# Layer 1 scheduling: placement of the softmax steps among the PE products, and the Vector engine's order of bank evacuations and weighing

A Trainium2 kernel in raw Bass, reviewed for correctness before it was run.

## The reference

~~~python
import numpy as np
import jax
import jax.numpy as jnp
def _softmax(x, axis=-1):
    return jax.nn.softmax(x, axis=axis)
def _gelu(x):
    return jax.nn.gelu(x, approximate=True)
def _silu(x):
    return jax.nn.silu(x)
def _sigmoid(x):
    return jax.nn.sigmoid(x)
def _layernorm(x, axis=-1, eps=1e-5):
    m = jnp.mean(x, axis=axis, keepdims=True)
    v = jnp.var(x, axis=axis, keepdims=True)
    return (x - m) / jnp.sqrt(v + eps)
def _scatter_add(tgt, idx, src, axis=0):
    return tgt.at[idx].add(src)
def _segment_sum(src, seg, n):
    return jax.ops.segment_sum(src, seg, n)
kernel_name = 'mk_conv_preact_d2_conv_nchw768_32eb48'
def setup_inputs(seed: int = 0):
    np.random.seed(seed)
    _w = jnp.asarray
    def _rec_inputs():
        import jax
        import jax.numpy as jnp
        _gk = jax.random.key(seed)
        x = -0.0001538 + 1 * jax.random.normal(jax.random.fold_in(_gk, 1), (2, 768, 64, 64), jnp.float32)
        return x
    x = _rec_inputs()
    def _L0_conv_setup():
        import jax, jax.numpy as jnp
        import numpy as np
        B, DM, H, W = (2, 768, 64, 64)
        EXPAND, DSTATE, DCONV = (2, 4, 3)
        DI = DM * EXPAND
        R = DM // 16
        key = jax.random.key(seed)
        ks = jax.random.split(key, 8)
        s = 0.02
        dt = jnp.exp(jax.random.uniform(ks[5], (1, DI)) * (np.log(0.1) - np.log(0.001)) + np.log(0.001))
        dt = jnp.clip(dt, 0.0001)
        inv_dt = dt + jnp.log(-jnp.expm1(-dt))
        A_log = jnp.log(jnp.arange(1, DSTATE + 1, dtype=jnp.float32))
        A_log = jnp.broadcast_to(A_log[None, None, :], (1, DI, DSTATE))
        return {'hidden_states': jax.random.normal(ks[0], (B, DM, H, W), jnp.float32), 'in_proj_w': jax.random.normal(ks[1], (DI, DM), jnp.float32) * s, 'conv_w': jax.random.normal(ks[2], (DI, 1, DCONV, DCONV), jnp.float32) * s, 'conv_b': jnp.zeros((DI,), jnp.float32), 'x_proj_w': jax.random.normal(ks[3], (R + 2 * DSTATE, DI), jnp.float32) * s, 'dt_w': jax.random.uniform(ks[4], (1, DI, R), jnp.float32, -R ** (-0.5), R ** (-0.5)), 'dt_b': inv_dt, 'A_log': A_log, 'D_param': jnp.ones((1, DI), jnp.float32), 'ln_g': jnp.ones((DI,), jnp.float32), 'ln_b': jnp.zeros((DI,), jnp.float32), 'out_proj_w': jax.random.normal(ks[6], (DM, DI), jnp.float32) * s}
    _L0_conv_all = _L0_conv_setup()
    _L0_conv_in = {k: v for k, v in _L0_conv_all.items() if k in ('in_proj_w', 'conv_w', 'conv_b', 'x_proj_w', 'dt_w', 'dt_b', 'A_log', 'D_param', 'ln_g', 'ln_b', 'out_proj_w', )}
    del _L0_conv_all
    def _L1_conv_setup():
        import jax, jax.numpy as jnp
        import numpy as np
        HEADS = 12
        key = jax.random.key(seed)
        k1, k2, k3 = jax.random.split(key, 3)
        B, C, H, W = (16, 768, 64, 64)
        x = jax.random.normal(k1, (B, C, H, W), dtype=jnp.float32)
        W_qkv = jax.random.normal(k2, (C, C), dtype=jnp.float32) * 0.02
        W_out = jax.random.normal(k3, (C, C), dtype=jnp.float32) * 0.02
        temp = jnp.ones((HEADS, 1), dtype=jnp.float32)
        return {'x': x, 'W_qkv': W_qkv, 'W_out': W_out, 'temp': temp}
    _L1_conv_all = _L1_conv_setup()
    _L1_conv_in = {k: v for k, v in _L1_conv_all.items() if k in ('W_qkv', 'W_out', 'temp', )}
    del _L1_conv_all
    return {
        "x": x,
        "L0_conv_in_proj_w": _L0_conv_in["in_proj_w"],
        "L0_conv_conv_w": _L0_conv_in["conv_w"],
        "L0_conv_conv_b": _L0_conv_in["conv_b"],
        "L0_conv_x_proj_w": _L0_conv_in["x_proj_w"],
        "L0_conv_dt_w": _L0_conv_in["dt_w"],
        "L0_conv_dt_b": _L0_conv_in["dt_b"],
        "L0_conv_A_log": _L0_conv_in["A_log"],
        "L0_conv_D_param": _L0_conv_in["D_param"],
        "L0_conv_ln_g": _L0_conv_in["ln_g"],
        "L0_conv_ln_b": _L0_conv_in["ln_b"],
        "L0_conv_out_proj_w": _L0_conv_in["out_proj_w"],
        "L1_conv_W_qkv": _L1_conv_in["W_qkv"],
        "L1_conv_W_out": _L1_conv_in["W_out"],
        "L1_conv_temp": _L1_conv_in["temp"],
    }
def reference(x, L0_conv_in_proj_w, L0_conv_conv_w, L0_conv_conv_b, L0_conv_x_proj_w, L0_conv_dt_w, L0_conv_dt_b, L0_conv_A_log, L0_conv_D_param, L0_conv_ln_g, L0_conv_ln_b, L0_conv_out_proj_w, L1_conv_W_qkv, L1_conv_W_out, L1_conv_temp):
    import jax
    import jax.numpy as jnp
    def _L0_conv_ref(hidden_states, in_proj_w, conv_w, conv_b, x_proj_w, dt_w, dt_b, A_log, D_param, ln_g, ln_b, out_proj_w):
        import jax, jax.numpy as jnp
        import numpy as np
        B, DM, H, W = (2, 768, 64, 64)
        EXPAND, DSTATE, DCONV = (2, 4, 3)
        DI = DM * EXPAND
        R = DM // 16
        b, dm, h, w = hidden_states.shape
        L = h * w
        hs = jnp.transpose(hidden_states, (0, 2, 3, 1))
        x = hs @ in_proj_w.T
        xs = jnp.transpose(x, (0, 3, 1, 2))
        pad = (DCONV - 1) // 2
        xs = jax.lax.conv_general_dilated(xs, conv_w, (1, 1), ((pad, pad), (pad, pad)), feature_group_count=xs.shape[1], dimension_numbers=('NCHW', 'OIHW', 'NCHW')) + conv_b[None, :, None, None]
        xs = xs * jax.nn.sigmoid(xs)
        xs_seq = jnp.transpose(xs, (0, 2, 3, 1)).reshape(b, L, -1)
        x_dbl = xs_seq @ x_proj_w.T
        dt, Bs, Cs = jnp.split(x_dbl, [R, R + DSTATE], axis=-1)
        delta = jnp.einsum('blr,dr->bdl', dt, dt_w[0])
        delta = jax.nn.softplus(delta + dt_b[0][None, :, None])
        u = jnp.transpose(xs_seq, (0, 2, 1))
        A = -jnp.exp(A_log[0])
        dA = jnp.exp(delta[..., None] * A[None, :, None, :])
        dBu = (delta * u)[..., None] * Bs[:, None, :, :]
        def comb(e1, e2):
            a1, x1 = e1
            a2, x2 = e2
            return (a2 * a1, a2 * x1 + x2)
        _, states = jax.lax.associative_scan(comb, (dA, dBu), axis=2)
        y = jnp.einsum('bdln,bln->bdl', states, Cs) + D_param[0][None, :, None] * u
        y = jnp.transpose(y, (0, 2, 1))
        mu = y.mean(-1, keepdims=True)
        var = y.var(-1, keepdims=True)
        y = (y - mu) * jax.lax.rsqrt(var + 1e-05) * ln_g + ln_b
        y = y.reshape(b, h, w, -1)
        out = y @ out_proj_w.T
        return jnp.transpose(out, (0, 3, 1, 2))
    def _L1_conv_ref(x, W_qkv, W_out, temp):
        import jax, jax.numpy as jnp
        import numpy as np
        HEADS = 12
        B, C, H, W = x.shape
        N = H * W
        d = C // HEADS
        x3 = jnp.transpose(x, (0, 2, 3, 1)).reshape(B, N, C)
        w = (x3 @ W_qkv.T).reshape(B, N, HEADS, d).transpose(0, 2, 1, 3)
        norm = jnp.sqrt(jnp.sum(w * w, axis=2, keepdims=True))
        w_normed = w / jnp.maximum(norm, 1e-12)
        w_sq = w_normed ** 2
        logits = jnp.sum(w_sq, axis=-1) * temp
        Pi = jax.nn.softmax(logits, axis=1)
        Pi_n = Pi / (jnp.sum(Pi, axis=-1, keepdims=True) + 1e-08)
        dots = jnp.einsum('bhn,bhnd->bhd', Pi_n, w ** 2)[:, :, None, :]
        attn = 1.0 / (1.0 + dots)
        out = -(w * Pi[..., None]) * attn
        out = out.transpose(0, 2, 1, 3).reshape(B, N, C)
        out = out @ W_out.T
        return out.reshape(B, H, W, C).transpose(0, 3, 1, 2)
    def _gn(v, G=32, eps=1e-5):
        B_, C_, H_, W_ = v.shape
        g = v.reshape(B_, G, C_ // G, H_, W_)
        m = jnp.mean(g, axis=(2, 3, 4), keepdims=True)
        s = jnp.var(g, axis=(2, 3, 4), keepdims=True)
        return ((g - m) / jnp.sqrt(s + eps)).reshape(v.shape)
    def _ln_c(v, eps=1e-6):
        m = jnp.mean(v, axis=1, keepdims=True)
        s = jnp.var(v, axis=1, keepdims=True)
        return (v - m) / jnp.sqrt(s + eps)
    def _ln_t(v, eps=1e-5):
        m = jnp.mean(v, axis=-1, keepdims=True)
        s = jnp.var(v, axis=-1, keepdims=True)
        return (v - m) / jnp.sqrt(s + eps)
    def _to_tokens(v):
        B_, C_, H_, W_ = v.shape
        return v.reshape(B_, C_, H_ * W_).transpose(0, 2, 1)
    def _from_tokens(t, like):
        B_, C_, H_, W_ = like.shape
        return t.transpose(0, 2, 1).reshape(B_, C_, H_, W_)
    x = x + _L0_conv_ref(_gn(x), L0_conv_in_proj_w, L0_conv_conv_w, L0_conv_conv_b, L0_conv_x_proj_w, L0_conv_dt_w, L0_conv_dt_b, L0_conv_A_log, L0_conv_D_param, L0_conv_ln_g, L0_conv_ln_b, L0_conv_out_proj_w)
    x = x + _L1_conv_ref(_gn(x), L1_conv_W_qkv, L1_conv_W_out, L1_conv_temp)
    return x
_drawn_inputs = setup_inputs
def setup_inputs(seed=0):
    import zlib
    import numpy as np
    out = dict(_drawn_inputs(seed))
    spreads = {'L0_conv_conv_b': (0.0, 0.1),
     'L0_conv_D_param': (1.0, 0.2),
     'L0_conv_ln_g': (1.0, 0.2),
     'L0_conv_ln_b': (0.0, 0.1),
     'L1_conv_temp': (1.0, 0.6)}
    factors = {'L0_conv_x_proj_w': 8.0,
     'L0_conv_dt_w': 8.0,
     'L0_conv_dt_b': 8.0,
     'L0_conv_A_log': 8.0,
     'L1_conv_W_qkv': 3.797,
     'L1_conv_W_out': 3.797}
    for name, (base, spread) in spreads.items():
        noise = np.random.default_rng([zlib.crc32(name.encode()), seed]).standard_normal(out[name].shape)
        drawn = base * np.exp(spread * noise) if base else spread * noise
        out[name] = jnp.asarray(drawn.astype(out[name].dtype))
    for name, factor in factors.items():
        out[name] = (out[name] * factor).astype(out[name].dtype)
    return out
~~~

## The kernel before

This version passed the check below.

Parts that the change does not touch are left out, as marked.

~~~python
from contextlib import ExitStack
import concourse.bass as bass
from concourse import mybir
from concourse.alu_op_type import AluOpType as ALU
F32 = mybir.dt.float32
F32R = mybir.dt.float32r
ACT = mybir.ActivationFunctionType
AX = mybir.AxisListType
P = 128
EXPSET = "natural_log_exp_and_others"
SPSET = "softplus"
SILUSET = "silu_and_others"
def wait(eng, sem, value):
    if value > 0:
        eng.wait_ge(sem, value)
def mean_var(vec, v, nc, s, sums, squares, n, own, tmp, shift_scale, shift_bias):
    m, q, r, d = (tmp[:, i:i + 1] for i in range(8, 12))
    nc.vector.reduce_sum(m, sums, AX.X).then_inc(s, 1)
    nc.vector.reduce_sum(q, squares, AX.X).then_inc(s, 1)
    nc.vector.reciprocal(r, shift_scale).then_inc(s, 1)
    vec.wait_ge(s, v + 3)
    nc.vector.tensor_scalar(own[:, 0:1], m, 1.0 / n, None, ALU.mult).then_inc(s, 1)
# ... lines 23 to 32 left out
MV = 10
# ... lines 34 to 73 left out
GN_V, GN_P, GN_A = 11, 2, 2
def build(nc, x, win, wout, xpw, dtw, cw, cols, alog, wqkv, wo2, temp, quad_d, pick_d, sel_d, selb_d,
          ident_d, out):
    B, C, H, W = x.shape
    T = H * W
    ROWS = 8
    N = ROWS * W
    CPB = H // ROWS
    NCH = B * CPB
    XT = C // P
    K = win.shape[0]
    NT = NCH * K
    R = dtw.shape[0]
    NS = 4
    PW = W + 2
    XTR = x.rearrange("b (p t) h w -> b p t (h w)", t=XT)
    OUTR = out.rearrange("b (p t) h w -> b p t (h w)", t=XT)
    x1_d = nc.dram_tensor("x1_scratch", [B, P, XT, T], F32).ap()
    woc_d = nc.dram_tensor("wout_scratch", [XT, P, K, P], F32).ap()
    bc_d = nc.dram_tensor("bc_scratch", [NCH, 2 * NS, N], F32).ap()
    q_d = nc.dram_tensor("q_scratch", [B, XT, CPB, P, N], F32).ap()
    with ExitStack() as keep:
        def sbk(name, shape):
            return keep.enter_context(nc.sbuf_tensor(name, shape, F32))
# ... lines 98 to 105 left out
        with nc.sbuf_tensor("rings_e", [P, 2 * XT * C], F32) as both_e:
            pass
        w_split = keep.enter_context(nc.sbuf_tensor("w_split", [P, 2 * XT * C], F32R))
        with nc.sbuf_tensor("rings_f", [P, 20 * N], F32) as both_f:
            pass
        x_split = keep.enter_context(nc.sbuf_tensor("x_split", [P, 20 * N], F32R))
        first = {n: keep.enter_context(nc.semaphore("t_" + n)) for n in "gv gp ga mv wh wl xn hi lo".split()}
        first["wq"] = [keep.enter_context(nc.semaphore(f"t_wq{m}")) for m in range(XT)]
        first["xl"] = [keep.enter_context(nc.semaphore(f"t_xl{n}")) for n in range(10)]
# ... lines 115 to 119 left out
        shared = dict(B=B, C=C, T=T, N=N, ROWS=ROWS, W=W, CPB=CPB, NCH=NCH, XT=XT, K=K, NT=NT, R=R, NS=NS, PW=PW,
                      XTR=XTR, OUTR=OUTR, x1_d=x1_d, woc_d=woc_d, bc_d=bc_d, q_d=q_d, quad=quad, gsc=gsc, gbi=gbi,
# ... lines 122 to 127 left out
def layer0(nc, g):
# ... lines 129 to 133 left out
    DI = K * P
    with ExitStack() as ctx:
        def sb(name, shape):
            return ctx.enter_context(nc.sbuf_tensor(name, shape, F32))
# ... lines 138 to 151 left out
        NB = T // 512
        NW, NO, NV, NX, NG, ND = 3, 2, 3, 2, 3, 5
        NU = 3 * K + 4
        HALF = K // 2
        UU, EE, FF = g["both_u"], g["both_e"], g["both_f"]
        first, x_first, w_first = g["first"], g["x_first"], g["w_first"]
        WX = g["w_split"].rearrange("p (m t h q) -> p m t h q", m=XT, t=XT, h=2)
        XH = g["x_split"].rearrange("p (s h n) -> p s h n", h=2, n=N)
        WV = sb("win_v", [P, NW * XT * P + NV * (ROWS + 2) * PW])
        WR = WV[:, 0:NW * XT * P].rearrange("p (s t q) -> p s t q", s=NW, t=XT)
        OR = FF[:, 16 * N:16 * N + NO * HALF * P].rearrange("p (s k q) -> p s k q", s=NO, k=HALF)
        VS = WV[:, NW * XT * P:].rearrange("p (s r w) -> p s r w", s=NV, r=ROWS + 2)
        HA = sb("halo", [P, K, 2, W])
        UY = UU[:, 0:NU * N].rearrange("p (s n) -> p s n", n=N)
        BC = FF[:, 0:2 * NS * N].rearrange("p (s n) -> p s n", n=N)
        BB, CB = BC[:, 0:NS, :], BC[:, NS:2 * NS, :]
        XN = UU[:, NU * N:NU * N + XT * (N + W)].rearrange("p (t n) -> p t n", t=XT)
        XR = FF[:, 10 * N:12 * N].rearrange("p (s n) -> p s n", s=NX)
        G = EE[:, 0:NG * NS * N].rearrange("p (g s n) -> p g s n", g=NG, s=NS)
        DL = EE[:, 12 * N:17 * N].rearrange("p (s n) -> p s n", n=N)
        DU = EE[:, 17 * N:18 * N]
        SQ = FF[:, 12 * N:14 * N].rearrange("p (s n) -> p s n", n=N)
        LS = UU[:, 47 * N:48 * N]
        CT = FF[:, 8 * N:10 * N].rearrange("p (s n) -> p s n", s=2)
        RS = FF[:, 14 * N:15 * N]
        XD = FF[:, 15 * N:16 * N]
        JK = ctx.enter_context(nc.sbuf_tensor("sq_out", [P, N], mybir.dt.bfloat16))
        ST = sb("state", [P, K, NS])
        def ps(name, shape):
            return ctx.enter_context(nc.psum_tensor(name, shape, F32))
# ... lines 182 to 184 left out
        def sem(name):
            return ctx.enter_context(nc.semaphore(name))
# ... lines 187 to 201 left out
        L_CONV, S_SP, L_CH, L_SCAN, L_Y, L_SQ = 2, 15, 16, 17, 18, 19
        NSP = 4
        S_XP, S_LN, S_OP = (12, 13, 14), 31, 31
        S_OV = S_OP + 2
        CL = NCH - 1
        CE = CL - 1
        S_E = S_OP + K * CE
        HE = 2 * XT * CE
        OE = XT * CE
        ORDER_E = (2, 0, 1, 3, 4, 5)
        EARLY_E = {S_E - 6: (0, 0, 4), S_E - 5: (1, 0, 4), S_E - 4: (0, 4, 8), S_E - 3: (1, 4, 8), S_E - 1: (0, 8, 12),
                   S_E + 1: (1, 8, 12)}
        LAST = {S_E + 5: (((2, 3), 0, 6),), S_E + 6: (((4,), 0, 7),), S_E + 7: (((0,), 0, 8),), S_E + 8: (((1,), 0, 9),),
# ... lines 215 to 218 left out
        SLOTS = K * CL + S_LN + 3
# ... lines 220 to 223 left out
        WT = UY[:, 18:36, :].rearrange("p c n -> p (c n)").rearrange("p (k m) -> p k m", k=K)
        WSTORE = woc_d.rearrange("m p k q -> p k m q")
        MEANS = XR[:, :, 0:H2]
        XRAW = G[:].rearrange("p g s n -> p (g s) n")
# ... lines 228 to 233 left out
        PAR = 16 * (len(params) + 1)
        WIN = 16
        WST = WIN + 16 * K
        SET_X, SET_L, SET_F, SET_B = 1, 8, 9, 10
        PM = 2
        def scaled(c):
            return XT * min(c + 1, 2) + XT // 2 * max(c - 1, 0) + joints(c)
        WOA = XN[:].rearrange("p t n -> p (t n)")[:, 0:2 * K * P].rearrange("p (m k q) -> p m k q", m=2, k=K)
        WOB = WV[:, 0:2 * K * P].rearrange("p (m k q) -> p m k q", m=2, k=K)
# ... lines 243 to 248 left out
        PE_TAPS = ((0, 0), (1, 1), (2, 1), (2, 2))
# ... lines 250 to 255 left out
        BUILT = {2: 24, 3: 25, 4: 26, 5: 27, 8: 16, 9: 17, 10: 18, 11: 19, 12: 20, 13: 21, 17: 22, 18: 23}
# ... lines 257 to 264 left out
        PAIRS = {0: (0,), 2: (2,), 4: (4,), 6: (6,), 8: (8, 10)}
# ... lines 266 to 287 left out
        NPIECE = CPB * XT
        NBH = NB // 2
        AHEAD = 17
        LOADED = {16: 0, 17: 0, 18: 1, 19: 1, 20: 2, 21: 3, 22: 4, 23: 5}
# ... lines 292 to 328 left out
        TAPS = [(dy, dx) for dy in range(3) for dx in range(3) if (dy, dx) not in ((1, 1), (2, 1), (2, 2))]
# ... lines 330 to 354 left out
        with nc.Block() as block:
# ... lines 356 to 485 left out
            def _(pe):
# ... lines 487 to 513 left out
                def in_proj(i, fold_of, pair_of, S):
                    c, j = divmod(i, K)
                    lo, hi = cols_of(c)
                    pe.wait_ge(s_win[i % NW], 16 * (i // NW + 1))
                    if joint(c) or c > 0 and j > 0:
                        pe.wait_ge(s_xn, scaled(c))
                    wait(pe, s_vev, same_bank(i) + 1)
# ... lines 521 to 733 left out
            def _(act):
# ... lines 735 to 908 left out
                for S in range(SLOTS):
# ... lines 910 to 973 left out
                    pairs = pairs_at(S)
                    if len(pairs) == 1 and (S % 4 == 1 or S < S_SP):
                        nc.scalar.preload_act_table_set(SPSET)
                        softplus(pairs[0])
# ... lines 978 to 1300 left out
def layer1(nc, g):
# ... lines 1302 to 1305 left out
    NH = 12
    TB = N // P
    NXH, NSQ, NJ, NRX, NXS = 10, 4, 3, 4, 3
    UC = B * CPB
    UNITS = 2 * UC
    with ExitStack() as ctx:
        def sb(name, shape, dtype=F32):
            return ctx.enter_context(nc.sbuf_tensor(name, shape, dtype))
        WX = g["w_split"].rearrange("p (m t h q) -> p m t h q", m=XT, t=XT, h=2)
        XH = g["x_split"].rearrange("p (s h n) -> p s h n", h=2, n=N)
        WW = g["both_u"].rearrange("p (t n) -> p t n", t=XT)
        SQ = sb("w_sq", [P, NSQ, N])
        JK = sb("q_ring", [P, NJ, N])
        RX = sb("x1_ring", [P, NRX, N])
        LT = sb("logits_t", [P, N])
        PT = sb("pi_t", [P, N], F32R)
# ... lines 1322 to 1334 left out
        WR = RX[:].rearrange("p s n -> p (s n)")[:, 0:2 * C].rearrange("p (s q o) -> p s q o", s=2, q=XT)
        SB0 = SQ[:].rearrange("p s n -> p (s n)")[:, 0:C]
        banks = ctx.enter_context(nc.psum_tensor("banks", [P, 8, N], F32))
        p_pb, p_lt, p_pt = banks[:, 3:5, :], banks[:, 5, :], banks[:, 6, :]
        p_lg, p_sh, p_sm = banks[:, 7, 0:TB * NH], banks[:, 7, 64:64 + XT], banks[:, 7, 128:130]
        def sem(name):
            return ctx.enter_context(nc.semaphore(name))
# ... lines 1342 to 1354 left out
        NM, NN, NF = 3, 4, 6
# ... lines 1356 to 1384 left out
        with nc.Block() as block:
# ... lines 1386 to 1436 left out
                        load_tile(u + 1, q)
                    load_x1(u, 2)
                    load_x1(u, 3)
                    if u == UNITS - 1:
                        store_last(0)
                        store_last(1)
                    if u == UC - 1:
                        for m in range(XT):
                            load_wo(m)
                    load_x1(u, 4)
                    load_x1(u, 5)
                    load_tile(u + 1, 4)
                    load_tile(u + 1, 5)
                    load_x1(u + 1, 0)
                    load_x1(u + 1, 1)
                for m in range(2, XT):
                    store_last(m)
                for n in range(NRX):
                    sp.wait_ge(s_os[n], 16 * ((XT * (UC - 1) - n + NRX - 1) // NRX))
                    sp.wait_ge(s_ob[n], 16 * (2 if (n - 2) % NRX < 2 else 1))
            @block.gpsimd
            def _(pool):
                nc.gpsimd.memset(SB0, 0.0).then_inc(s_zero, 1)
                nc.gpsimd.memset(fsel[:], 0.0).then_inc(s_zero, 1)
                nc.gpsimd.memset(lsel[:], 0.0).then_inc(s_zero, 1)
                nc.gpsimd.memset(pi[:], 0.0).then_inc(s_zero, 1)
                def store_q(cc, t):
                    n = XT * cc + t
                    pool.wait_ge(s_q, n + 1)
                    nc.gpsimd.dma_start(q_d[cc // CPB, t, cc % CPB], JK[:, n % NJ, :]).then_inc(s_qs[n % NJ], 16)
                def store_out(u, m):
                    if not is_c(u):
                        return
                    b, k = bk(u)
                    r = XT * (u - UC) + m
                    pool.wait_ge(s_ev, XT * u + m + 1)
                    nc.gpsimd.dma_start(OUTR[b, :, m, k * N:(k + 1) * N], RX[:, r % NRX, :])\
                      .then_inc(s_os[r % NRX], 16)
                for u in range(UNITS):
                    store_out(u - 1, 4)
                    store_out(u - 1, 5)
                    if u == UNITS - 1:
                        continue
                    cc = soft(u)
                    if cc is None:
                        for m in range(4):
                            store_out(u, m)
                    elif cc % CPB == 0:
                        store_out(u, 0)
                        store_out(u, 1)
                        store_q(cc, 0)
                        store_q(cc, 1)
                        store_out(u, 2)
                        store_q(cc, 2)
                        store_q(cc, 3)
                        store_out(u, 3)
                        store_q(cc, 4)
                        store_q(cc, 5)
                    else:
                        for m in range(3):
                            store_q(cc, 2 * m)
                            store_q(cc, 2 * m + 1)
                            store_out(u, m)
                        store_out(u, 3)
            @block.tensor
            def _(pe):
                def logits(cc, tiles):
                    for t in tiles:
                        n = XT * cc + t
                        pe.wait_ge(s_w2, n + 1)
                        pe.wait_ge(s_lsel, cc // CPB + 1)
                        wait(pe, s_lt, cc)
                        last = nc.tensor.matmul(p_lt[32 * (t % 4):32 * (t % 4) + 32, :], lsel[:, t, :],
                                                SQ[:, n % NSQ, :], start=(t < 4), stop=(t >= 2),
                                                tile_position=(0, 32 * (t % 4)))
                    last.then_inc(s_lgp, len(tiles) // 2)
                def logits_by_token(cc):
                    pe.wait_ge(s_lt, cc + 1)
                    wait(pe, s_lz, cc)
                    for tb in range(TB):
                        last = nc.tensor.matmul(p_lg[:, tb * NH:(tb + 1) * NH], LT[:, tb * P:(tb + 1) * P], fsel[:],
                                                start=True, stop=True)
                    last.then_inc(s_tl, 1)
                def pi_by_head(cc):
                    pe.wait_ge(s_pi, 2 * (cc + 1))
                    wait(pe, s_pl, cc)
                    wait(pe, s_sum, cc)
                    for tb in range(TB):
                        last = nc.tensor.transpose(p_pt[0:64, tb * P:(tb + 1) * P], pi[:, tb, :], ident[:])
                    last.then_inc(s_tp, 1)
                def broadcast(cc, t):
                    n = XT * cc + t
                    pe.wait_ge(s_pl, cc + 1)
                    wait(pe, s_q, n - 1)
                    nc.tensor.matmul(p_pb[:, n % 2, :], selb[:, t * P:(t + 1) * P], PT[:],
                                     start=True, stop=True).then_inc(s_pb, 1)
                def sum_by_channel(b):
                    pe.wait_ge(s_sh, b + 1)
                    for t in range(XT):
                        last = nc.tensor.matmul(p_sh[:, t:t + 1], f32(selb[0:NH, t * P:(t + 1) * P]),
                                                sh[:, b, CPB:CPB + 1], start=True, stop=True)
                    last.then_inc(s_sp, 1)
                FIRST = {CPB: ((0, 5), (1, 2), (1, 4), (2, 1), (2, 5), (3, 1), (3, 3), (3, 5), (4, 1)),
                         UC: ((1, 3), (2, 1), (2, 4), (3, 1), (3, 3), (3, 5), (4, 0), (4, 2), (4, 4))}
                def between(u, m, q):
                    cc = soft(u)
                    if u == 1 and (m, q) in ((0, 3), (1, 1)):
                        first_step = q == 3
                        pe.wait_ge(s_gv, GN_V + (1 if first_step else 5))
                        nc.tensor.matmul(p_sm[:, 0:1] if first_step else p_sm[:, 1:2], quad[:],
                                         gtmp[:, 0:1] if first_step else gtmp[:, 2:3], start=True, stop=True)\
                          .then_inc(s_gp, 1)
                    if cc is None:
                        return
                    k = cc % CPB
                    at = (m, q)
                    if k == 0:
                        place = FIRST[u].index(at) if at in FIRST[u] else None
                        if place == 0:
                            logits(cc, (0, 1, 2, 3))
                        if place == 1:
                            logits(cc, (4, 5))
                        if place == 2:
                            logits_by_token(cc)
                        if place == 3:
                            pi_by_head(cc)
                        if place == 4:
                            broadcast(cc, 0)
                            broadcast(cc, 1)
                        if place in (5, 6, 7, 8):
                            broadcast(cc, place - 3)
                        if at == (3, 5):
                            logits(cc + 1, (0, 1, 2, 3))
                        if at == (4, 3):
                            logits(cc + 1, (4, 5))
                        if at == (4, 5):
                            logits_by_token(cc + 1)
                        return
                    more = k < CPB - 1
                    if k == 1 and at == (0, 3):
                        pi_by_head(cc)
                    if at == (0, 5):
                        broadcast(cc, 0)
                        broadcast(cc, 1)
                    if at == (1, 5):
                        broadcast(cc, 2)
                        broadcast(cc, 3)
                        if more:
                            logits(cc + 1, (0, 1, 2, 3))
                    if at == (2, 5):
                        broadcast(cc, 4)
                        broadcast(cc, 5)
                    if at == (3, 5):
                        if more:
                            logits(cc + 1, (4, 5))
                        else:
                            sum_by_channel(cc // CPB)
                    if at == (4, 2) and more:
                        logits_by_token(cc + 1)
                    if at == (4, 5) and more:
                        pi_by_head(cc + 1)
                def products(u, ms):
                    for q in range(XT):
                        h = XT * u + q
                        for m in ms:
                            if q == 0:
                                if u == 0:
                                    pe.wait_ge(s_wl, m + 1)
                                if u == UC:
                                    pe.wait_ge(s_ol, m + 1)
                                wait(pe, s_ev, XT * u + m - 2)
                            if m == 0:
                                pe.wait_ge(s_lo, h + 1)
                            nc.tensor.matmul(bank(m), WX[:, m, q, 0, :], hi(h), start=(q == 0), stop=False)
                            nc.tensor.matmul(bank(m), WX[:, m, q, 0, :], lo(h), start=False, stop=False)
                            last = nc.tensor.matmul(bank(m), WX[:, m, q, 1, :], hi(h), start=False,
                                                    stop=(q == XT - 1))
                            if q == XT - 1:
                                last.then_inc(s_acc, 1)
                        if ms[-1] == XT - 1 and q < XT - 1:
                            last.then_inc(s_mm, 1)
                        between(u, ms[0], q)
                for u in range(UNITS):
                    if u == CPB:
                        pe.wait_ge(s_par, 16 * 9)
                    for m in range(4):
                        products(u, (m,))
                    if u < UNITS - 1:
                        products(u, (4, 5))
                    else:
                        products(u, (4,))
                        products(u, (5,))
            @block.scalar
            def _(act):
                def split_wo(m):
                    act.wait_ge(s_wor[m % 2], 16 * (m // 2 + 1))
                    act.wait_ge(s_acc, XT * (UC - 1) + m + 1)
                    nc.scalar.activation(WX[:, m, :, 0, :], WR[:, m % 2], ACT.Copy).then_inc(s_oh, 1)
                def prepare(u, q):
                    if u >= UNITS:
                        return
                    h = XT * u + q
                    b, k = bk(u)
                    act.wait_ge(s_xl[h % NXH], 16 * (h // NXH + 1))
                    if is_c(u):
                        act.wait_ge(s_fin, NF * (b + 1))
                        nc.scalar.activation(hi(h), raw(h), ACT.Copy,
# ... lines 1644 to 1774 left out
            def _(vec):
# ... lines 1776 to 1779 left out
                def rest(u, q):
# ... lines 1781 to 1783 left out
                    b, k = bk(u)
                    vec.wait_ge(s_hi, h + 1)
                    if is_c(u):
                        nc.vector.scalar_tensor_tensor(lo(h), raw(h), small[:, b, 5, q:q + 1], f32(hi(h)),
                                                       ALU.mult, ALU.subtract).then_inc(s_lo, 1)
                    else:
                        nc.vector.tensor_sub(lo(h), raw(h), f32(hi(h))).then_inc(s_lo, 1)
                def take(u, m):
                    if u < 0:
                        return
                    n = XT * u + m
                    vec.wait_ge(s_acc, n + 1)
                    if is_c(u):
                        r = n - XT * UC
                        vec.wait_ge(s_rx[r % NRX], 16 * (r // NRX + 1))
                        o = RX[:, r % NRX, :]
                        nc.vector.tensor_tensor(o, o, bank(m), ALU.add).then_inc(s_ev, 1)
                    else:
                        if u >= CPB:
                            vec.wait_ge(s_dn, n - XT * CPB + 1)
                        nc.vector.tensor_copy(wcol(u, m), bank(m)).then_inc(s_ev, 1)
                def selector(b):
                    vec.wait_ge(s_ss, XT * CPB * (b + 1))
                    nc.vector.reduce_sum(small[:, b, 0, :], n2[:, b], AX.X).then_inc(s_n2, 1)
                    vec.wait_ge(s_n2, NN * b + 1)
                    nc.vector.tensor_scalar(small[:, b, 0, :], small[:, b, 0, :], 1e-24, None, ALU.max)\
                      .then_inc(s_n2, 1)
                    vec.wait_ge(s_n2, NN * b + 2)
                    nc.vector.reciprocal(small[:, b, 1, :], small[:, b, 0, :]).then_inc(s_n2, 1)
                    vec.wait_ge(s_n2, NN * b + 3)
                    nc.vector.tensor_mul(small[:, b, 6, :], small[:, b, 1, :], tmpc[:]).then_inc(s_n2, 1)
                    vec.wait_ge(s_n2, NN * b + 4)
                    wait(vec, s_lgp, XT // 2 * CPB * b)
                    nc.vector.tensor_tensor(lsel[:, :, 0:NH], sel[:],
                                            small[:, b, 6, :].unsqueeze(2).broadcast_to([P, XT, NH]),
                                            ALU.mult).then_inc(s_lsel, 1)
                lg = p_lg.rearrange("p (t h) -> p t h", h=NH)
                def less_max(cc):
                    vec.wait_ge(s_tl, cc + 1)
                    nc.vector.tensor_reduce(mx[:, 0, :], lg, AX.X, ALU.max).then_inc(s_mx, 1)
                    vec.wait_ge(s_mx, NM * cc + 1)
                    wait(vec, s_pi, 2 * cc)
                    nc.vector.tensor_tensor(lz[:], lg, mx[:, 0, :].unsqueeze(2).broadcast_to([P, TB, NH]),
                                            ALU.subtract).then_inc(s_lz, 1)
                def over_sum(cc):
                    vec.wait_ge(s_ez, cc + 1)
                    nc.vector.reduce_sum(mx[:, 1, :], lz[:], AX.X).then_inc(s_mx, 1)
                    vec.wait_ge(s_mx, NM * cc + 2)
                    nc.vector.reciprocal(mx[:, 2, :], mx[:, 1, :]).then_inc(s_mx, 1)
                    vec.wait_ge(s_mx, NM * cc + 3)
                    wait(vec, s_tp, cc)
                    for d in (0, 32):
                        nc.vector.tensor_tensor(pi[:, :, d:d + NH], lz[:],
                                                mx[:, 2, :].unsqueeze(2).broadcast_to([P, TB, NH]),
                                                ALU.mult).then_inc(s_pi, 1)
                def rest_pi(cc):
                    vec.wait_ge(s_pt, cc + 1)
                    nc.vector.tensor_sub(PT[32:32 + NH, :], p_pt[32:32 + NH, :], f32(PT[32:32 + NH, :]))\
                      .then_inc(s_pl, 1)
                def weigh(cc, t):
                    n = XT * cc + t
                    o = wcol(cc, t)
                    vec.wait_ge(s_pb, n + 1)
                    if n >= NJ:
                        vec.wait_ge(s_qs[n % NJ], 16 * (n // NJ))
                        vec.wait_ge(s_dn, n - NJ + 1)
                    nc.vector.tensor_tensor(JK[:, n % NJ, :], o, p_pb[:, n % 2, :], ALU.mult).then_inc(s_q, 1)
                    vec.wait_ge(s_q, n + 1)
                    nc.vector.tensor_tensor_reduce(out=o, in0=o, in1=JK[:, n % NJ, :], scale=1.0, scalar=0.0,
                                                   op0=ALU.mult, op1=ALU.add,
                                                   accum_out=dn[:, cc // CPB, t, cc % CPB:cc % CPB + 1])\
                      .then_inc(s_dn, 1)
                def sum_pi(b):
                    vec.wait_ge(s_sum, CPB * (b + 1))
                    nc.vector.reduce_sum(sh[:, b, CPB:CPB + 1], sh[:, b, 0:CPB], AX.X).then_inc(s_sh, 1)
                def attention(b):
                    f0 = NF * b
                    s2, s3, s4, s5 = (small[:, b, n, :] for n in (2, 3, 4, 5))
                    vec.wait_ge(s_dn, XT * CPB * (b + 1))
                    nc.vector.reduce_sum(s2, dn[:, b], AX.X).then_inc(s_fin, 1)
                    vec.wait_ge(s_sp, b + 1)
                    nc.vector.tensor_scalar(s3, p_sh, 1e-8, None, ALU.add).then_inc(s_fin, 1)
                    vec.wait_ge(s_fin, f0 + 2)
                    nc.vector.reciprocal(s4, s3).then_inc(s_fin, 1)
                    vec.wait_ge(s_fin, f0 + 3)
                    nc.vector.tensor_mul(s2, s2, s4).then_inc(s_fin, 1)
                    vec.wait_ge(s_fin, f0 + 4)
                    nc.vector.tensor_scalar(s3, s2, -1.0, -1.0, ALU.mult, ALU.add).then_inc(s_fin, 1)
                    vec.wait_ge(s_fin, f0 + 5)
                    nc.vector.reciprocal(s5, s3).then_inc(s_fin, 1)
                    vec.wait_ge(s_fin, f0 + 6)
                def norm(b):
                    mean_var(vec, MV * b, nc, s_mv, sum1[:, b], sq1[:, b], XT * T, gtmp[:, 0:2], gtmp,
                             gsc[:, b:b + 1], gbi[:, b:b + 1])
                    steps(b)[0](GN_V * b, GN_P * b, GN_A * b)
                rest(0, 4)
                rest(0, 5)
                for u in range(UNITS):
                    if u == CPB:
                        vec.wait_ge(s_par, 16 * 9)
                    cc = soft(u)
                    nxt = u + 1
                    k = u % CPB
                    if u != UC:
                        take(u - 1, 4)
                        take(u - 1, 5)
                    if cc is None:
                        if u == 1:
                            vec.wait_ge(s_gv, GN_V)
                            norm(1)
                        for q in range(XT):
                            rest(nxt, q)
                            if q < 4:
                                take(u, q)
                    elif k == 0:
                        selector(cc // CPB)
                        if u == UC:
                            rest_wo(4)
                            rest_wo(5)
                        rest(nxt, 0)
                        early = is_c(u)
                        if early:
                            take(u, 0)
                            take(u, 1)
                        less_max(cc)
                        over_sum(cc)
                        rest(nxt, 1)
                        if early:
                            take(u, 2)
                        rest_pi(cc)
                        rest(nxt, 2)
                        weigh(cc, 0)
                        if not early:
                            take(u, 0)
                        weigh(cc, 1)
                        if not early:
                            take(u, 1)
                        weigh(cc, 2)
                        if not early:
                            take(u, 2)
                        weigh(cc, 3)
                        take(u, 3)
                        weigh(cc, 4)
                        weigh(cc, 5)
                        rest(nxt, 3)
                        rest(nxt, 4)
                        rest(nxt, 5)
                    elif k < CPB - 1:
                        if k == 1:
                            less_max(cc)
                            over_sum(cc)
                        rest_pi(cc)
                        rest(nxt, 0)
                        for m in range(3):
                            weigh(cc, 2 * m)
                            weigh(cc, 2 * m + 1)
                            take(u, m)
                            rest(nxt, m + 1)
                        take(u, 3)
                        less_max(cc + 1)
                        rest(nxt, 4)
                        over_sum(cc + 1)
                        rest(nxt, 5)
                    else:
                        rest_pi(cc)
                        sum_pi(cc // CPB)
                        for m in range(2):
                            weigh(cc, 2 * m)
                            weigh(cc, 2 * m + 1)
                            take(u, m)
                            if u == UC - 1:
                                rest_wo(m)
                        weigh(cc, 4)
                        weigh(cc, 5)
                        take(u, 2)
                        attention(cc // CPB)
                        if u == UC - 1:
                            rest_wo(2)
                        take(u, 3)
                        if u == UC - 1:
                            rest_wo(3)
                        for q in range(XT):
                            if u == UC - 1 and q == 3:
                                take(u, 4)
                                take(u, 5)
                            rest(nxt, q)
                take(UNITS - 1, 4)
                take(UNITS - 1, 5)
def kernel(**inputs):
    import numpy as np
    import concourse.bacc as bacc
    from concourse.bass_utils import run_bass_kernel_spmd
    a = {n.replace("L0_conv_", "").replace("L1_conv_", "l1_"): np.asarray(v) for n, v in inputs.items()}
    C, DI = 768, 1536
    XT, K = C // P, DI // P
    NH = a["l1_temp"].shape[0]
    def col(v):
        return v.reshape(K, P).T
    head = np.arange(C) // (C // NH)
    pick = np.zeros((P, 2, P), np.float32)
    pick[:64, 0] = pick[64:, 1] = 1.0 / (32 * DI)
    arrays = {
        "x": a["x"],
        "win": a["in_proj_w"].reshape(K, P, P, XT).transpose(0, 2, 3, 1),
        "wout": a["out_proj_w"].T.reshape(K, P, P, XT).transpose(1, 0, 3, 2).reshape(P, K, C),
        "xpw": a["x_proj_w"].T.reshape(K, P, -1).transpose(1, 0, 2),
        "dtw": a["dt_w"][0].T,
        "cw": a["conv_w"].reshape(K, P, 9).transpose(1, 0, 2),
        "cols": np.stack([col(a["conv_b"]), col(a["dt_b"][0]), col(a["D_param"][0]), col(a["ln_g"]),
                          col(a["ln_b"])], axis=1),
        "alog": a["A_log"][0].reshape(K, P, -1).transpose(1, 0, 2).reshape(P, -1),
        "wqkv": a["l1_W_qkv"].T.reshape(P, XT, C),
        "wo2": a["l1_W_out"].T.reshape(XT, P, P, XT).transpose(1, 0, 3, 2).reshape(P, XT, C),
        "temp": a["l1_temp"][head, 0].reshape(XT, P).T,
        "quad_d": np.kron(np.eye(P // 4), np.full((4, 4), 0.25)).astype(np.float32),
        "pick_d": pick,
        "sel_d": (head.reshape(XT, P).T[:, :, None] == np.arange(NH)).astype(np.float32),
        "selb_d": (np.arange(NH)[:, None] == head).astype(np.float32),
        "ident_d": np.eye(P, dtype=np.float32),
    }
    arrays = {"in_" + n: np.ascontiguousarray(v) for n, v in arrays.items()}
    nc = bacc.Bacc("TRN2", target_bir_lowering=False, num_devices=1)
    args = [nc.dram_tensor(n, v.shape, mybir.dt.from_np(v.dtype), kind="ExternalInput").ap()
            for n, v in arrays.items()]
    out = nc.dram_tensor("out", a["x"].shape, F32, kind="ExternalOutput").ap()
    build(nc, *args, out)
    r = run_bass_kernel_spmd(nc, [arrays], core_ids=[0])
    return r.results[0]["out"]
~~~

## The change

The change retunes the order in which layer 1 interleaves the softmax and weighing work with the projection matmuls. On the Vector engine, product banks are evacuated earlier in the first soft unit of a batch, so that the PE gets its three rotating banks back sooner. In the second soft unit, the last two evacuations of the previous unit are placed around the softmax steps instead of in front of them. On the PE, logits, transposes and broadcasts of unit `UC` move a little later, to match when the Vector engine can feed them.

~~~diff
--- before.py
+++ after.py
@@ -1536,9 +1536,9 @@
                         last = nc.tensor.matmul(p_sh[:, t:t + 1], f32(selb[0:NH, t * P:(t + 1) * P]),
                                                 sh[:, b, CPB:CPB + 1], start=True, stop=True)
                     last.then_inc(s_sp, 1)
                 FIRST = {CPB: ((0, 5), (1, 2), (1, 4), (2, 1), (2, 5), (3, 1), (3, 3), (3, 5), (4, 1)),
-                         UC: ((1, 3), (2, 1), (2, 4), (3, 1), (3, 3), (3, 5), (4, 0), (4, 2), (4, 4))}
+                         UC: ((1, 3), (2, 2), (2, 5), (3, 2), (3, 4), (3, 5), (4, 0), (4, 2), (4, 4))}
                 def between(u, m, q):
                     cc = soft(u)
                     if u == 1 and (m, q) in ((0, 3), (1, 1)):
                         first_step = q == 3
@@ -1883,9 +1883,9 @@
                         vec.wait_ge(s_par, 16 * 9)
                     cc = soft(u)
                     nxt = u + 1
                     k = u % CPB
-                    if u != UC:
+                    if u != UC and (cc is None or k != 1):
                         take(u - 1, 4)
                         take(u - 1, 5)
                     if cc is None:
                         if u == 1:
@@ -1911,17 +1911,17 @@
                         if early:
                             take(u, 2)
                         rest_pi(cc)
                         rest(nxt, 2)
+                        if not early:
+                            take(u, 0)
                         weigh(cc, 0)
                         if not early:
-                            take(u, 0)
+                            take(u, 1)
                         weigh(cc, 1)
                         if not early:
-                            take(u, 1)
+                            take(u, 2)
                         weigh(cc, 2)
-                        if not early:
-                            take(u, 2)
                         weigh(cc, 3)
                         take(u, 3)
                         weigh(cc, 4)
                         weigh(cc, 5)
@@ -1930,9 +1930,11 @@
                         rest(nxt, 5)
                     elif k < CPB - 1:
                         if k == 1:
                             less_max(cc)
+                            take(u - 1, 4)
                             over_sum(cc)
+                            take(u - 1, 5)
                         rest_pi(cc)
                         rest(nxt, 0)
                         for m in range(3):
                             weigh(cc, 2 * m)
~~~

## The check

The check is the build for the chip, then a run in the instruction-level simulator with its race detector on. The run must end, and the outputs must be finite and agree with the reference within bounds. The ways it can end:

A. it passes
B. a data race: two accesses to the same memory (SBUF, PSUM or DRAM) that nothing orders, a PSUM bank conflict among them
C. a semaphore race: a wait that different increments can meet, or an increment or clear that is not ordered with a wait and can change what the wait sees
D. deadlock or hang: instructions wait on each other for ever, whether the build finds the cycle, the simulator stops, or the run times out
E. NaN or inf turns up in an output or on the way
F. wrong values: finite, but they differ from the reference by more than the check allows
G. a read of memory that was never written or still holds another tile's data, or an access out of bounds
H. the build refuses the kernel: no space, an operand or instruction that the hardware rules do not allow, or a check of the builder such as low-precision accumulation
I. the chip stops the program with an error

## The review, before the run

**Numbers.** B=2, N=512, CPB=8, XT=6, UC=16, UNITS=32. `soft` and `is_c` are left out, but their values follow from other lines. `FIRST` is indexed with `u` only when `cc % CPB == 0`, and its keys are 8 and 16, so soft chunks 0 and 8 start at u=8 and u=16. The out-projection ring index `n - XT * UC` makes `is_c(u)` mean u >= 16. So `early` is False at u=8 and True at u=16.

**Least trusted place: the `k == 0` branch at u=8.** The Vector order is now `rest(nxt, 2)`, `take(u, 0)`, `weigh(cc, 0)`, `take(u, 1)`, `weigh(cc, 1)`, `take(u, 2)`, `weigh(cc, 2)`.
- At u=8, `take` goes through its non-`is_c` arm. That arm has `if u >= CPB: vec.wait_ge(s_dn, n - XT * CPB + 1)`. For m=0, n=48, so the wait is `s_dn >= 1`.
- The only shown increment of `s_dn` is the `tensor_tensor_reduce` in `weigh`, one per call. `attention` confirms that count by waiting for `XT * CPB * (b + 1)`.
- No `weigh` runs before u=8, since soft chunk 0 is the first. `s_dn` is therefore 0 when `take(8, 0)` is reached.
- The increment to 1 comes from `weigh(0, 0)`, which is now the next call on the same engine. The Vector stream is in order (the Trainium skill, "PSUM — Partial Sum Buffer", calls its queue strict FIFO), so that call cannot pass the wait.
- The old order ran `weigh(0, 0)` first, and the wait for 1 was then met.

The wait is not superfluous. The threshold pairs tile n with tile n-48, so `wcol(8, m)` takes the storage of `wcol(0, m)`. `weigh(0, m)` still reads and rewrites that storage. Deleting the wait would overwrite w before it was weighed.

**Effect on other engines.** `s_ev` stays at 48. The PE passes m=0, 1 and 2 of u=8, which need at most 48. It stops at m=3, where `wait(pe, s_ev, XT * u + m - 2)` wants 49. The broadcasts of tiles 0 and 1 are issued at (2, 5), so `s_pb` is not what blocks. No shown instruction on another engine raises `s_dn`.

**Other edits.**
- u=9: `take(8, 4)` and `take(8, 5)` need `s_dn` of 5 and 6, which u=8 would have produced. `less_max(1)` ahead of them needs `s_tl >= 2`. The PE issues that at u=8, (4, 5), and the bank waits before it need `s_ev` only up to 51, which is `take(8, 2)`. The visible lines close no cycle here.
- The guard `u != UC and (cc is None or k != 1)` skips only u=9 and u=17 besides u=16. Both reach the `k == 1` lines, so each tile is still taken exactly once and in ascending order.
- u=16: `take(16, 0)` and `take(16, 1)` precede `less_max(8)`, which waits for the PE at (2, 5). The PE needs `s_ev` of at most 96 for that, which is `take(15, 5)`, already done at the end of u=15. `take(16, 2)` precedes `rest_pi`, so m=5 gets its 99.
- The new `FIRST[UC]` still has nine strictly ascending places, so every softmax step is issued once and in order. Broadcast t waits for `s_q >= n - 1`, which protects the two `p_pb` banks.
- The reordered `take` at u=16 is skipped because `early` is True, so only batch 0's first soft unit is exposed.

**Races, shapes, numerics.** No operand, shape, dtype or semaphore target changes. The `JK` ring and the `s_qs` waits are untouched. Units 0 to 7 execute as before, so nothing new can go wrong before u=8. The build has no new allocation or operand to refuse.

Chances: A 2%, B 1%, C 1%, D 94%, E 0.5%, F 0.5%, G 0.5%, H 0.5%, I 0%.

Forecast: D

## The result

The version deadlocked.

~~~text
DeadlockException: Deadlock detected!
simulate(): machine quiescent with 21 timeline(s) still parked — deadlock:
  core 0 I-29175: parked on SemWait { wait: SyncWait { sync_type: semaphore, id: 108, ant_name: Some("t_lo"), wait_mode: sem_ge_imm, wait_value: Some(58), wait_reg: None }, receive_overhead_ns: 0 }
  core 0 I-29768: parked on SemWait { wait: SyncWait { sync_type: semaphore, id: 245, ant_name: Some("t_q"), wait_mode: sem_ge_imm, wait_value: Some(1), wait_reg: None }, receive_overhead_ns: 8 }
  core 0 I-31205: parked on DeviceAcquire { device: Engine { engine: PE, component: WAIT_STAGE }, role: OTHER, parts: DeviceParts { mask: 65535, mode: 0 } }
  core 0 I-31205: parked on SemWait { wait: SyncWait { sync_type: semaphore, id: 228, ant_name: Some("t_ev"), wait_mode: sem_ge_imm, wait_value: Some(49), wait_reg: None }, receive_overhead_ns: 29 }
  core 0 I-31206: parked on DeviceAcquire { device: Engine { engine: PE, component: WAIT_STAGE }, role: OTHER, parts: DeviceParts { mask: 65535, mode: 0 } }
  core 0 I-31207: parked on DeviceAcquire { device: Engine { engine: PE, component: WAIT_STAGE }, role: OTHER, parts: DeviceParts { mask: 65535, mode: 0 } }
  core 0 I-31208: parked on DeviceAcquire { device: Engine { engine: PE, component: WAIT_STAGE }, role: OTHER, parts: DeviceParts { mask: 65535, mode: 0 } }
  core 0 I-31209: parked on DeviceAcquire { device: Engine { engine: PE, component: WAIT_STAGE }, role: OTHER, parts: DeviceParts { mask: 65535, mode: 0 } }
  core 0 I-31210: parked on DeviceAcquire { device: Engine { engine: PE, component: WAIT_STAGE }, role: OTHER, parts: DeviceParts { mask: 65535, mode: 0 } }
  core 0 I-31212: parked on DeviceAcquire { device: Engine { engine: PE, component: WAIT_STAGE }, role: OTHER, parts: DeviceParts { mask: 65535, mode: 0 } }
  core 0 I-35384: parked on SemWait { wait: SyncWait { sync_type: semaphore, id: 228, ant_name: Some("t_ev"), wait_mode: sem_ge_imm, wait_value: Some(49), wait_reg: None }, receive_overhead_ns: 4 }
  core 0 I-36822: parked on SemWait { wait: SyncWait { sync_type: semaphore, id: 246, ant_name: Some("t_dn"), wait_mode: sem_ge_imm, wait_value: Some(1), wait_reg: None }, receive_overhead_ns: 7 }
  core 0 I-36824: parked on DeviceAcquire { device: Engine { engine: DVE, component: WAIT_STAGE }, role: OTHER, parts: DeviceParts { mask: 65535, mode: 0 } }
  core 0 I-36826: parked on DeviceAcquire { device: Engine { engine: DVE, component: WAIT_STAGE }, role: OTHER, parts: DeviceParts { mask: 65535, mode: 0 } }
[cut]
~~~

## The repair

A later version passed the same check. Against the failing version:

~~~diff
--- before.py
+++ after.py
@@ -1530,19 +1530,19 @@
                     wait(pe, s_q, n - 1)
                     nc.tensor.matmul(p_pb[:, n % 2, :], selb[:, t * P:(t + 1) * P], PT[:],
                                      start=True, stop=True).then_inc(s_pb, 1)
                 def sum_by_channel(b):
                     pe.wait_ge(s_sh, b + 1)
                     for t in range(XT):
                         last = nc.tensor.matmul(p_sh[:, t:t + 1], f32(selb[0:NH, t * P:(t + 1) * P]),
                                                 sh[:, b, CPB:CPB + 1], start=True, stop=True)
                     last.then_inc(s_sp, 1)
-                FIRST = {CPB: ((0, 5), (1, 2), (1, 4), (2, 1), (2, 5), (3, 1), (3, 3), (3, 5), (4, 1)),
+                FIRST = {CPB: ((0, 5), (1, 2), (1, 4), (2, 1), (2, 3), (3, 1), (3, 3), (3, 5), (4, 1)),
                          UC: ((1, 3), (2, 2), (2, 5), (3, 2), (3, 4), (3, 5), (4, 0), (4, 2), (4, 4))}
                 def between(u, m, q):
                     cc = soft(u)
                     if u == 1 and (m, q) in ((0, 3), (1, 1)):
                         first_step = q == 3
                         pe.wait_ge(s_gv, GN_V + (1 if first_step else 5))
                         nc.tensor.matmul(p_sm[:, 0:1] if first_step else p_sm[:, 1:2], quad[:],
                                          gtmp[:, 0:1] if first_step else gtmp[:, 2:3], start=True, stop=True)\
                           .then_inc(s_gp, 1)
@@ -1905,28 +1905,30 @@
                         if early:
                             take(u, 0)
                             take(u, 1)
                         less_max(cc)
                         over_sum(cc)
                         rest(nxt, 1)
                         if early:
                             take(u, 2)
                         rest_pi(cc)
-                        rest(nxt, 2)
+                        if early:
+                            rest(nxt, 2)
+                        weigh(cc, 0)
                         if not early:
                             take(u, 0)
-                        weigh(cc, 0)
+                            rest(nxt, 2)
+                        weigh(cc, 1)
                         if not early:
                             take(u, 1)
-                        weigh(cc, 1)
+                        weigh(cc, 2)
                         if not early:
                             take(u, 2)
-                        weigh(cc, 2)
                         weigh(cc, 3)
                         take(u, 3)
                         weigh(cc, 4)
                         weigh(cc, 5)
                         rest(nxt, 3)
                         rest(nxt, 4)
                         rest(nxt, 5)
                     elif k < CPB - 1:
                         if k == 1:
~~~

## Which parts matter

Each of these was run through the same check:

- only the part of the repair at lines 1539 to 1539 (from `FIRST = {CPB: ((0, 5), (1, 2), (1, 4), (2, 1), (2, 5), (3, 1), (3, 3),`) of the failing version: deadlocked, as before
- only the part of the repair at lines 1914 to 1923 (from `rest(nxt, 2)`) of the failing version: passed the check

## Why

**The fault.** At u=8 the failing version puts `take(u, 0)` in front of `weigh(cc, 0)` in the Vector engine's code. `early` is False there. `soft(8)` gives chunk 0, because `FIRST` is indexed with u=8 (`CPB`) only when `cc % CPB == 0`, and later chunks follow one per unit.

`take(8, 0)` has n = 6·8 + 0 = 48. Since u >= CPB, it runs `vec.wait_ge(s_dn, n - XT * CPB + 1)`, which is `s_dn >= 1`. The only increments of `s_dn` in the printed code come from the `tensor_tensor_reduce` in `weigh`, one per call. No `weigh` has run yet, so `s_dn` is 0.

In code order the waiter is `take(8, 0)`, and the holder `weigh(0, 0)` comes directly after it in the same in-order stream. The Vector engine therefore waits for an instruction it cannot reach.

**The message.**
- I-36822 is parked on `t_dn` with value 1, and two further entries (I-36824, I-36826) sit behind it in the DVE wait stage.
- `weigh(0, 3)` would also ask for `s_dn >= 1` (n − NJ + 1 with n=3). It is ruled out because another waiter still wants `t_q` >= 1, so no `weigh` has raised `s_q`.
- That `t_q` waiter fits `store_q(0, 0)` on the Pool engine, which waits for n + 1 = 1.
- I-31205, at PE, is parked on `t_ev` >= 49. That fits m=3 of u=8: 48 + 3 − 2 = 49, which `take(8, 0)` would have supplied.
- The `t_lo` >= 58 waiter needs `rest(9, 3)` (h = 57). That call comes after `weigh(cc, 5)`.
- I-35384 also waits for `t_ev` >= 49. Its code is left out. Its number lies between the PE and DVE entries, which fits the Scalar engine.

All of these waiters depend on the stuck Vector stream.

**Three inverted pairs.** `take(8, 1)` needs `s_dn >= 2` and `take(8, 2)` needs 3, and the failing version places each one call ahead of `weigh(cc, 1)` and `weigh(cc, 2)`. Correcting only the first pair would, by this arithmetic, move the stall to `take(8, 1)` (not run).

**The repair.** The part at lines 1914 to 1923 passed alone, so it removes the fault. It puts `weigh(cc, 0)`, `weigh(cc, 1)` and `weigh(cc, 2)` each in front of the `take` of the same number, as the version before had them. Each wait is then met by an earlier instruction.

This is a cure. The wait stays in place, and it still keeps `take(8, m)` from writing `wcol(8, m)` before `weigh(0, m)` has finished with its tile. `wcol` is left out; the offset of 48 tiles in the wait shows the intended sharing.

Within that part, moving `rest(nxt, 2)` behind `take(u, 0)` when not early should not matter. The version before had it in front of `weigh(cc, 0)` and passed. The run does not separate these lines (not run).

**Unrelated lines.** The `FIRST[CPB]` edit at line 1539, from (2, 5) to (2, 3), deadlocked when applied alone and was not needed for the pass. The failing version's new `FIRST[UC]`, its guard `u != UC and (cc is None or k != 1)` and its two takes in the `k == 1` branch all remain in the passing version, so they are not the fault.

**Not settled.** The tool output is cut, so the remaining parked timelines are not seen. The list gives no engine for some waiters.

## On a chip

Yes, a chip would hang too (not run there): the Trainium skill, "PSUM — Partial Sum Buffer", says the Vector engine's queue is strict FIFO, so `weigh(0, 0)` cannot overtake the wait in front of it. "Debugging Trainium Hangs" lists an unsatisfiable set of semaphore waits among the causes of a kernel hang.

## The review in hindsight

The review was right in letter and cause. The deciding step was to put real numbers into `n - XT * CPB + 1` for the moved `take(8, 0)`, get 1, and then look for the increment: "No `weigh` runs before u=8". It then placed the only source of that increment after the wait on the same engine.

The run bears out its figure for the PE. It predicted that the PE would stop at m=3 wanting 49, and I-31205 is parked on `t_ev` at 49. Its clearance of the u=9 and u=16 edits holds, since they remain in the version that passes.

It worked out only the first of the three moved takes. `take(8, 1)` and `take(8, 2)` were also one `weigh` short. The forecast did not need this, but a repair does, because fixing one pair would leave the next stuck.

## What to carry to other kernels

When calls are reordered within one engine's stream, find every semaphore wait inside the moved call, including those behind an `if` in a helper, and evaluate its threshold at the first trip where it applies. If the increment that meets it comes from the same engine, that instruction must stay earlier in code order, because a strict FIFO queue cannot reach past the wait. Check every pair that moved, not only the first, and keep a wait that guards reused storage: restore the order instead of dropping the wait.
